# A change to a kernel

A Trainium2 kernel in raw Bass. Each change is traced through the code before it is run; then its result is given, and at the end why.

## The inputs

From the reference program:

~~~python
kernel_name = 'mk_audio_tower_d2_tok_audfeat1024_r4_10583d'
~~~

The reference program's inputs, by name, type and shape:

~~~text
x: float32 [64, 64, 256]
L0_tok_W1: float32 [1024, 256]
L0_tok_b1: float32 [256]
L0_tok_W2: float32 [256, 256]
L0_tok_b2: float32 [256]
L0_attn_w_q: float32 [256, 256]
L0_attn_w_k: float32 [256, 256]
L0_attn_w_v: float32 [256, 256]
L0_attn_w_o: float32 [256, 256]
L0_ffn_w_gate: float32 [256, 8]
L0_ffn_w_expert: float32 [256, 256]
L0_ffn_b_expert: float32 [256]
L1_attn_phazor_real: float32 [256]
L1_attn_phazor_imag: float32 [256]
L1_attn_phazor_init_real: float32 [256]
L1_attn_phazor_init_imag: float32 [256]
L1_attn_last_conv_real: float32 [256]
L1_attn_last_conv_imag: float32 [256]
L1_ffn_Wg: float32 [256, 8]
L1_ffn_W1: float32 [8, 256, 512]
L1_ffn_W2: float32 [8, 256, 512]
L1_ffn_W3: float32 [8, 512, 256]
~~~

## The kernel

This version passes the check below. Parts that the changes do not touch are left out, as marked.

~~~python
from contextlib import ExitStack
import concourse.bass as bass
from concourse import mybir
F32 = mybir.dt.float32
BF16 = mybir.dt.bfloat16
I32 = mybir.dt.int32
ALU = mybir.AluOpType
ACT = mybir.ActivationFunctionType
AX = mybir.AxisListType.X
def audio_tower_kernel(
    nc, x, W1, b1, W2, b2, w_q, w_k, w_v, w_o, w_gate, w_expert, b_expert,
    ph_re, ph_im, pi_re, pi_im, lc_re, lc_im, Wg, M1, M2, M3, out,
):
    P = 128
    B, V, T_IN = x.shape
    DM = W1.shape[1]
    CH = DM // P
# ... lines 18 to 20 left out
    TILES = NTOK // P
    TS = 4
    STEPS = TILES // TS
    SB = B // STEPS
    SN = TS * P
# ... lines 26 to 29 left out
    VW = HD + 1
# ... lines 31 to 35 left out
    EPS = 1e-5
    MAGIC = 12582912.0
    EARLY = 2 * TS
    FIRST = TILES - TS
    FULL_EARLY, FULL = ((2 * n * P - E * (P - 1) + P - 1) // P for n in (EARLY, FIRST))
# ... lines 41 to 47 left out
    HALVED = [FULL + n for n, kind in enumerate(ORDER) if kind == "T"]
# ... lines 49 to 55 left out
    xs = nc.dram_tensor("mixture_rows_in", [NTOK, DM], F32, kind="Internal").ap()
# ... lines 57 to 59 left out
    with ExitStack() as ctx:
        def sb(name, shape, dt=F32):
            return ctx.enter_context(nc.sbuf_tensor(name, shape, dt))
        def sem(name):
            return ctx.enter_context(nc.semaphore(name))
# ... lines 65 to 71 left out
        ident = sb("ident", [P, P])
# ... lines 73 to 98 left out
        H = sb("H", [P, TILES, DM])
# ... lines 100 to 102 left out
        xqT = sb("xqT", [P, CH, SN], BF16)
        oq = sb("oq", [P, TS, DM], BF16)
        oqT = sb("oqT", [P, CH, SN], BF16)
# ... lines 106 to 116 left out
        xT3 = sb("xT3", [P, CH * SN])[:]
        RT = sb("RT", [P, CH * SN])[:]
# ... lines 119 to 121 left out
        h1T = part(M1s, VX_W + STRIDE * DM, CH * SN).rearrange("p (c n) -> p c n", c=CH)
        xin = part(M3s, 0, 2 * SB * T_IN).rearrange("p (u b t) -> p u b t", u=2, b=SB)
        xr = part(M2s, 0, 2 * STRIDE * SN).rearrange("p (u r b l) -> p u r b l", u=2, r=STRIDE, b=SB)
# ... lines 125 to 127 left out
        xT = part(x1, 0, CH * SN).rearrange("p (c n) -> p c n", c=CH)
        wraw = part(KT, 0, 4 * CH * DM).rearrange("p (w n) -> p w n", w=4)
        wter = PT[:].rearrange("p a h k -> p (a h k)").bitcast(BF16).rearrange("p (w c n) -> p w c n", w=4, c=CH)
        uR = [part(ktok, u * CH * SN, CH * SN) for u in range(2)]
        uI = part(qtok, 0, CH * SN)
# ... lines 133 to 157 left out
        x4T = [m.rearrange("p (c n) -> p c n", c=CH) for m in
               [part(vtok, 0, CH * SN)] * (STEPS - 1) + [part(WT, 0, 2 * CH * SN).bitcast(F32)]]
# ... lines 160 to 167 left out
        def stats(n):
            return {k: sb(f"{k}_{n}", s) for k, s in dict(
                st=[P, TS, 6], mv=[P, TS, 2], ve=[P, TS], rstd=[P, TS], bs=[P, 2, TS], bv=[P, 2, TS], bve=[P, TS],
# ... lines 171 to 203 left out
        psum = ctx.enter_context(nc.psum_tensor("psum", [P, 8, 512], F32))
        bank = [psum[:, i, :] for i in range(8)]
        def banks(i):
            return psum[:, i:i + 2, :].rearrange("p a b -> p (a b)")
        d_w1, d_x0, d_x1, d_w2, d_b, d_att = (
            sem(n) for n in "d_w1 d_x0 d_x1 d_w2 d_b d_att".split())
        d_we, d_vec, d_moe, d_m3, d_vp = (
            sem(n) for n in "d_we d_vec d_moe d_m3 d_vp".split())
        d_xs = [sem(f"d_xs{i}") for i in range(STEPS)]
        d_fetch0, d_fetch1, d_deliver = (sem(n) for n in "d_fetch0 d_fetch1 d_deliver".split())
        v_spare_free, p_spare_rank, v_spare_hot, p_spare = (
            sem(n) for n in "v_spare_free p_spare_rank v_spare_hot p_spare".split())
        d_rows = [sem(f"d_rows{i}") for i in range(STEPS)]
        v_gate_table, v_gate_slot, p_gate_table = (
            sem(n) for n in "v_gate_table v_gate_slot p_gate_table".split())
        g_const, g_pow, g_input_im, g_turned, v_state_re, v_state_im = (
            sem(n) for n in "g_const g_pow g_input_im g_turned v_state_re v_state_im".split())
        g_decay = sem("g_decay")
        v_tile, v_dst, v_ssm_added = (sem(n) for n in "v_tile v_dst v_ssm_added".split())
        v_chain, v_ask, v_batch_in, v_xq_rows, v_batch_att, v_oq_rows = (
            sem(n) for n in "v_chain v_ask v_batch_in v_xq_rows v_batch_att v_oq_rows".split())
        v_att_added, v_norm2, v_scales, v_qk, v_less_max, v_probsT = (
            sem(n) for n in "v_att_added v_norm2 v_scales v_qk v_less_max v_probsT".split())
        v_att_rows, v_abs_sum, v_ternary, v_ssm_out, v_mask = (
            sem(n) for n in "v_att_rows v_abs_sum v_ternary v_ssm_out v_mask".split())
        v_mask2, v_slot_expert, v_exp, v_gated, v_gate_in = (
            sem(n) for n in "v_mask2 v_slot_expert v_exp v_gated v_gate_in".split())
        v_logit_gap, v_norm3_in, v_norm4_in, v_columns_read, v_hot, v_row, v_src = (
            sem(n) for n in "v_logit_gap v_norm3_in v_norm4_in v_columns_read v_hot v_row v_src".split())
        v_kept, v_ffn_added, v_ranked, v_scan_in = (sem(n) for n in "v_kept v_ffn_added v_ranked v_scan_in".split())
        v_norm1_in, v_att_scale, a_norm1, a_att_quant, a_in_quant, a_norm2 = (
            sem(n) for n in "v_norm1_in v_att_scale a_norm1 a_att_quant a_in_quant a_norm2".split())
        p_abs_sum, p_ternaryT, p_layer1, p_layer2, p_batch_in, p_xqT = (
            sem(n) for n in "p_abs_sum p_ternaryT p_layer1 p_layer2 p_batch_in p_xqT".split())
        p_qkv, p_scores, p_values, p_batch_att, p_oqT, p_proj = (
            sem(n) for n in "p_qkv p_scores p_values p_batch_att p_oqT p_proj".split())
        p_norm2T, p_expert, p_places, p_places2, p_norm3T, p_ssm_rows = (
            sem(n) for n in "p_norm2T p_expert p_places p_places2 p_norm3T p_ssm_rows".split())
        p_norm4T, p_logits, p_slotT, p_up_h, p_up_g, p_actT = (
            sem(n) for n in "p_norm4T p_logits p_slotT p_up_h p_up_g p_actT".split())
        p_down, p_table = (
            sem(n) for n in "p_down p_table".split())
        a_norm3, a_norm4, a_ternaryT, a_pad, a_hidden, a_xqT = (
            sem(n) for n in "a_norm3 a_norm4 a_ternaryT a_pad a_hidden a_xqT".split())
        a_qkv, a_exp, a_oqT, a_norm2T, a_norm3T, a_norm4T = (
            sem(n) for n in "a_qkv a_exp a_oqT a_norm2T a_norm3T a_norm4T".split())
        a_pair_gate, a_gate, a_decay, a_slotT, a_silu, a_actT = (
# ... lines 251 to 258 stand in the diff
                eng.wait_ge(s, n)
        def done(slot, lag):
# ... lines 261 to 267 stand in the diff
            i = slot - lag
            return i if 0 <= i < STEPS else None
        LAGS = range(6)
        A_LAG, B_LAG, C_LAG, D_LAG, N_LAG, S_LAG = LAGS
        SLOTS_OF_STEPS = STEPS + C_LAG
        @block.sync
        def _(sp):
            w1_v = W1.rearrange("(v s r) d -> s v r d", s=2, r=STRIDE)
            xv = x.rearrange("b v t -> v b t")
            def load_x(i):
                s_x = (d_x0, d_x1)[i % 2]
                sp.dma_start(xin[0:64, i % 2], xv[:, SB * i:SB * (i + 1), :]).then_inc(s_x, 16)
                sp.dma_start(xin[64:128, i % 2, :, 0:T_IN - STRIDE],
                             xv[:, SB * i:SB * (i + 1), STRIDE:T_IN]).then_inc(s_x, 16)
            load_x(0)
            for s in range(2):
                sp.dma_start(W1s[64 * s:64 * s + 64], w1_v[s]).then_inc(d_w1, 16)
            for n, w in enumerate((w_q, w_k, w_v, w_o)):
                sp.dma_start(wraw[:, n, :].rearrange("p (c i) -> p c i", c=CH),
                             w.rearrange("(c p) i -> p c i", p=P)).then_inc(d_att, 16)
            sp.dma_start(W2s[:], W2.rearrange("(c p) d -> p c d", p=P)).then_inc(d_w2, 16)
            load_x(1)
            sp.dma_start(WE[:, :, 0:DM], w_expert.rearrange("(c p) d -> p c d", p=P)).then_inc(d_we, 16)
            sp.dma_start(WE[:, :, DM:], w_gate.rearrange("(c p) d -> p c d", p=P)).then_inc(d_we, 16)
            sp.dma_start(Wgs[:], Wg.rearrange("(c p) d -> p c d", p=P)).then_inc(d_we, 16)
            for i in range(2, STEPS):
                sp.wait_ge(a_plane, RH)
                wait(sp, a_sorted, i - 2)
                sp.wait_ge(v_plane, (STRIDE - RH) * (i - 1))
                load_x(i)
            sp.wait_ge(g_const, 19)
            for i in range(STEPS):
                sp.wait_ge(a_qkv, TS * (i + 1))
                if i > 0:
                    sp.wait_ge(p_values, BT * i)
                for b in range(BT):
                    for t in range(TS):
                        sp.dma_start(Vx[32 * t:32 * t + 32, b, t].rearrange("k h n -> k (h n)"),
                                     vtok[32 * b:32 * b + 32, t].rearrange("k h n -> k (h n)")).then_inc(d_vp, 16)
                if i == 1:
                    sp.wait_ge(a_sorted, STEPS - 1)
                    sp.wait_ge(v_plane, (STRIDE - RH) * STEPS)
                    sp.dma_start(M3s[:], M3.rearrange("e (c p) d -> p e c d", p=P)).then_inc(d_m3, 16)
                if i == 2:
                    sp.wait_ge(p_layer1, CH * STEPS)
                    sp.dma_start(M2s[:], M2.rearrange("e (c p) h -> p e c h", p=P)).then_inc(d_moe, 16)
            sp.wait_ge(p_values, BT * STEPS)
            sp.wait_ge(p_layer2, TS * STEPS)
            sp.dma_start(M1s[:], M1.rearrange("e (c p) h -> p e c h", p=P)).then_inc(d_moe, 16)
# ... lines 317 to 323 stand in the diff
        def _(pool):
            gp = nc.gpsimd
            gp.iota(row_no[:], pattern=[[1, P]], base=0, channel_multiplier=0,
                    allow_small_or_imprecise_dtypes=True).then_inc(g_const, 1)
            for t, v in ((ident_b, 0.0), (ident, 0.0), (tri_b, 1.0), (batch_mean, 1.0 / L), (ones_e, 1.0),
                         (ones, 1.0), (ones_b, 1.0), (mhalf, -0.5), (mask2, 0.0)):
                gp.memset(t[:], v).then_inc(g_const, 1)
            gp.iota(rank_w[:], pattern=[[-1, E]], base=E, channel_multiplier=0,
                    allow_small_or_imprecise_dtypes=True).then_inc(g_const, 1)
            gp.iota(slot_no[:], pattern=[[1, SLOTS]], base=0, channel_multiplier=0,
                    allow_small_or_imprecise_dtypes=True).then_inc(g_const, 1)
            pool.wait_ge(g_const, 12)
            for t in (ident_b, ident):
                gp.affine_select(out=t[:], in_=t[:], compare_op=ALU.not_equal, fill=1.0, base=0,
                                 pattern=[[-1, P]], channel_multiplier=1).then_inc(g_const, 1)
            gp.affine_select(out=tri_b[:], in_=tri_b[:], compare_op=ALU.is_ge, fill=0.0, base=0,
                             pattern=[[1, P]], channel_multiplier=-1).then_inc(g_const, 1)
            bm = batch_mean[:].rearrange("p (a b) -> p a b", b=L)
            gp.affine_select(out=bm, in_=bm, compare_op=ALU.is_ge, fill=0.0, base=0,
                             pattern=[[-L, BT], [0, L]], channel_multiplier=1).then_inc(g_const, 1)
            pool.wait_ge(g_const, 16)
# ... lines 345 to 366 left out
            def input_im(i):
                pool.wait_ge(v_scan_in, i + 1)
                wait(pool, v_ssm_out, i)
                gp.tensor_tensor(cbl(uI), cbl(xT3), table(Wi[:]), ALU.mult).then_inc(g_input_im, 1)
            def turn_re(i):
                uRs = uR[i % 2]
# ... lines 373 to 377 left out
            for slot in range(SLOTS_OF_STEPS):
# ... lines 379 to 387 left out
                if iB is not None:
                    power(SB1["rstd"][:], SB1["ve"][:])
# ... lines 390 to 393 left out
                if iN is not None:
                    wait(pool, a_norm3, TS * iN)
                    power(SE["rstd"][:], SE["ve"][:])
# ... lines 397 to 401 left out
                if iD is not None:
                    power(SD["rstd"][:], SD["ve"][:])
# ... lines 404 to 406 left out
            def rstd_norm3(i):
                pool.wait_ge(a_norm3, TS * i)
                power(SE["rstd"][:], SE["ve"][:])
            def rstd_norm4(i):
                wait(pool, a_norm4, TS * i)
                power(SR["rstd"][:], SR["ve"][:])
# ... lines 413 to 419 left out
            power(SD["rstd"][:], SD["ve"][:])
            def fetch(j):
# ... lines 422 to 432 left out
                rows = xs[0:(EARLY if j < FULL_EARLY else FIRST) * P, :] if j < FULL else xs
                gp.indirect_dma_start(xrow[:, j % 2, :], None, rows,
# ... lines 435 to 467 left out
            for j in range(SLOTS):
                split = j - 1 in HALVED
                if split:
# ... lines 471 to 481 left out
                if split:
# ... lines 483 to 487 left out
        def _(act):
            a = nc.scalar
            def pad(i):
                act.wait_ge((d_x0, d_x1)[i % 2], 32 * (i // 2 + 1))
                a.activation(xin[64:128, i % 2, :, T_IN - STRIDE:T_IN],
                             xin[64:128, i % 2, :, T_IN - STRIDE - 1:T_IN - STRIDE].to_broadcast([64, SB, STRIDE]),
                             ACT.Copy).then_inc(a_pad, 1)
            def sort_x(i):
                act.wait_ge(a_pad, i + 1)
                if i == 0:
                    for r in range(RH):
                        a.activation(xr[:, 0, r], xin_r[:, 0, r], ACT.Copy).then_inc(a_plane, 1)
                    return
                wait(act, p_layer1, CH * (i - 1))
                a.activation(xr[:, i % 2, 0:RH], xin_r[:, i % 2, 0:RH], ACT.Copy).then_inc(a_sorted, 1)
# ... lines 503 to 520 left out
            def norm(S, i, rows, ready, signal):
                act.wait_ge(ready, i + 1)
                for t in range(TS):
                    a.activation(rows[:, t, :], H[:, TS * i + t, :], ACT.Identity, bias=S["am"][:, t:t + 1],
                                 scale=S["rstd"][:, t:t + 1]).then_inc(signal, 1)
            def att_columns(i):
                act.wait_ge(p_oqT, i + 1)
                wait(act, p_proj, TS * i)
                a.activation(oqT[:].rearrange("p c n -> p (c n)"), bank[3].bitcast(BF16), ACT.Copy).then_inc(a_oqT, 1)
            def att_quant(i):
                act.wait_ge(v_att_scale, i + 1)
                for t in range(TS):
                    r = a.activation(O[i % 2][:, t, :], O[i % 2][:, t, :], ACT.Copy, bias=MAGIC,
                                     scale=SD["s"][:, t:t + 1])
                r.then_inc(a_att_quant, 1)
            def norm2_rows(i):
                act.wait_ge(v_norm2, i + 1)
                for t in range(TS):
                    a.activation(O[i % 2][:, t, :], H[:, TS * i + t, :], ACT.Identity, bias=SD["am"][:, t:t + 1],
                                 scale=SD["rstd"][:, t:t + 1]).then_inc(a_norm2, 1)
            def norm2_columns(i):
                act.wait_ge(p_norm2T, i + 1)
                a.activation(xT.rearrange("p c n -> p (c n)"), banks(0), ACT.Copy).then_inc(a_norm2T, 1)
            def expert_rows(i, tiles=range(TS)):
                wait(act, v_ffn_added, i)
                for t in tiles:
                    act.wait_ge(p_expert, TS * i + t + 1)
                    a.activation(EO[:, t, :], bank[6 + t % 2][:, 0:DE], ACT.Copy).then_inc(a_expert, 1)
            def keys_masked(i):
                act.wait_ge(v_qk, i + 1)
                kT = ktok[:, 1, :].rearrange("p (t n k) -> p t n k", t=TS, n=DBLK)
                for h in range(2):
                    r = a.activation(KT[:, :, :, 32 * h:32 * (h + 1)], kT, ACT.Copy, scale=head_mask[:, h:h + 1])
                r.then_inc(a_k_masked, 1)
            for slot in range(SLOTS_OF_STEPS):
# ... lines 556 to 573 left out
                if together:
# ... lines 575 to 577 left out
                    for t in range(TS):
                        r = a.activation(x1[:, t, :], H[:, TS * iB + t, :], ACT.Identity, bias=nm1[:, t:t + 1],
# ... lines 580 to 588 left out
                if together:
                    act.wait_ge(v_scales, iB + 1)
                    for t in range(TS):
                        r = a.activation(x1[:, t, :], x1[:, t, :], ACT.Copy, bias=MAGIC, scale=SB1["s"][:, t:t + 1])
                    r.then_inc(a_in_quant, 1)
                def embed(i):
                    for k in range(2):
                        act.wait_ge(p_layer2, TS * i + 2 * (k + 1))
                        r = a.activation(H[:, TS * i + 2 * k:TS * i + 2 * k + 2, :].rearrange("p t d -> p (t d)"),
                                         bank[6 + k], ACT.Copy)
                    r.then_inc(a_embed, 1)
                if iA == 0:
                    embed(0)
                    for c in range(CH):
                        act.wait_ge(p_ternaryT, c + 1)
                        a.activation(WT[:, c].rearrange("p w d -> p (w d)"), bank[4 + c].bitcast(BF16), ACT.Copy
# ... lines 605 to 607 left out
                if iB is not None:
                    act.wait_ge(p_xqT, iB + 1)
                    wait(act, p_qkv, TS * iB)
                    a.activation(xqT[:].rearrange("p c n -> p (c n)"), bank[4].bitcast(BF16), ACT.Copy).then_inc(a_xqT, 1)
# ... lines 612 to 617 left out
                if iB is not None:
# ... lines 619 to 623 left out
                    for t in range(TS):
                        act.wait_ge(p_qkv, TS * iB + t + 1)
                        qk = bank[(3, 5)[t % 2]]
                        a.activation(qtok[:, t, :], qk[:, 0:DM], ACT.Copy, scale=SB1["sw"][:, 0, t:t + 1])
                        a.activation(ktok[:, 0, DM * t:DM * (t + 1)], qk[:, DM:2 * DM], ACT.Copy,
                                     scale=SB1["sw"][:, 1, t:t + 1])
                        a.activation(vtok[:, t, :, 0:HD],
                                     bank[(2, 4)[t % 2]][:, 0:DM].rearrange("p (h d) -> p h d", d=HD),
                                     ACT.Copy, scale=SB1["sw"][:, 2, t:t + 1]).then_inc(a_qkv, 1)
# ... lines 633 to 636 left out
                if iN is not None:
# ... lines 638 to 641 left out
                    wait(act, g_input_im, iN)
                    a.activation(xT3, banks(0), ACT.Copy).then_inc(a_norm3T, 1)
                if iD is not None:
                    wait(act, v_xq_rows, done(slot, B_LAG))
                    if iD >= NORM2_ACT:
                        norm2_rows(iD)
                    norm2_columns(iD)
                if iB == 3:
                    keys_masked(iB)
                if iD is not None:
                    expert_rows(iD)
                if iB is not None and not (iB == 3):
                    keys_masked(iB)
            def norm4_columns(i):
                act.wait_ge(p_norm4T, i + 1)
                wait(act, p_logits, i)
                a.activation(x4T[i].rearrange("p c n -> p (c n)"), banks(0), ACT.Copy).then_inc(a_norm4T, 1)
            def table_rows(n):
                act.wait_ge(v_hot, n + 1)
                a.activation(tables[n][:, :, :, 1, :], in_slot[n], ACT.Copy, scale=row_p[:, 0:1]).then_inc(a_part, 1)
# ... lines 662 to 673 stand in the diff
            norm4_columns(1)
            act.wait_ge(p_scores, BT * STEPS)
            norm(SE, 2, N3_of[2], v_norm3_in, a_norm3)
            norm2_rows(STEPS - 1)
            gap_exp(1, slice(0, EARLY))
            norm2_columns(STEPS - 1)
            act.wait_ge(p_norm3T, 3)
            act.wait_ge(v_state_re, 2)
            act.wait_ge(g_input_im, 2)
            a.activation(xT3, banks(4), ACT.Copy).then_inc(a_norm3T, 1)
            table_rows(0)
            expert_rows(STEPS - 1)
            def last_norm3():
                act.wait_ge(d_xs[0], 16)
                norm(SE, 3, N3_of[3], v_norm3_in, a_norm3)
            def last_norm3_columns():
                act.wait_ge(p_norm3T, STEPS)
                act.wait_ge(v_columns_read, 1)
                for c in range(CH):
                    r = a.activation(xT3[:, SN * c:SN * (c + 1)], bank[(1, 7)[c]], ACT.Copy)
# ... lines 694 to 697 left out
            def late_norm4_columns(i):
                act.wait_ge(p_norm4T, i + 1)
                act.wait_ge(p_logits, i)
                for c in range(CH):
                    r = a.activation(x4T[i][:, c, :], bank[(1, 7)[c]], ACT.Copy)
                r.then_inc(a_norm4T, 1)
            def slot_rows(j, u):
                act.wait_ge(p_slotT, j + 1)
                a.activation(xrT[:, u].rearrange("p c n -> p (c n)"), bank[0][:, 0:DM], ACT.Copy).then_inc(a_slotT, 1)
# ... lines 707 to 709 left out
            def slot_act(j, u):
                act.wait_ge(p_actT, j + 1)
                a.activation(actT[:, u].rearrange("p c n -> p (c n)"), bank[4 + u], ACT.Copy).then_inc(a_actT, 1)
            def slot_out(j):
# ... lines 714 to 721 left out
                a.activation(yrow[:, j % 4, :], bank[6][:, 0:DM], ACT.Copy, scale=gate_slot[:, COLUMN[j]:COLUMN[j] + 1]
# ... lines 723 to 759 left out
        def _(dve):
# ... lines 761 to 769 left out
            def ask(ins):
                asked[0] += 1
                ins.then_inc(v_ask, 1)
            def answered(later=0):
                dve.wait_ge(g_pow, asked[0] - later)
            def sort_x(i):
                dve.wait_ge(a_pad, i + 1)
                wait(dve, p_layer1, CH * (i - 1))
                for r in range(RH, STRIDE):
                    v.tensor_copy(xr[:, i % 2, r], xin_r[:, i % 2, r]).then_inc(v_plane, 1)
            sort_x(0)
            dve.wait_ge(g_const, 16)
            ln(v.tensor_reduce(head_sum[:], ident[:].rearrange("p (b d) -> p b d", d=HD), AX, ALU.add))
# ... lines 783 to 793 left out
            ln(v.tensor_scalar(bias3[:], hi, ident[:, 0:1], None, ALU.mult))
            own()
            ln(v.tensor_tensor(bias_rest, bias_rest, mid, ALU.subtract))
            ln(v.scalar_tensor_tensor(bias3[:], mid, ident[:, 1:2], bias3[:], ALU.mult, ALU.add))
            own()
            v.scalar_tensor_tensor(bias3[:], bias_rest, ident[:, 2:3], bias3[:], ALU.mult, ALU.add).then_inc(v_biases, 1)
# ... lines 800 to 827 left out
            ask(v.tensor_tensor(t[2], t[14], t[15], ALU.add))
# ... lines 829 to 884 left out
            def norm_stats(S, rows, written=None):
                read = []
                for t_ in range(TS):
                    if written is not None and t_ < TS - 1:
                        own(written[t_])
                    elif written is not None:
                        dve.wait_ge(*written[t_])
                    read.append(ln(v.bn_stats(S["st"][:, t_, :], rows(t_))))
                for t_ in range(TS):
                    own(read[t_])
                    ln(v.bn_aggr(S["mv"][:, t_, :], S["st"][:, t_, :]))
                own()
            def ask_rstd(S):
                ask(v.tensor_scalar(S["ve"][:], S["mv"][:, :, 1], EPS, None, ALU.add))
            def minus_mean(S, signal):
                v.scalar_tensor_tensor(S["am"][:], S["mv"][:, :, 0], -1.0, S["rstd"][:], ALU.mult, ALU.mult
                                       ).then_inc(signal, 1)
            def scales(S, rows, weights, signal, later=0):
                ln(v.tensor_reduce(S["am"][:], rows, AX, ALU.max, apply_absolute_value=True))
                answered(later)
                own()
                ln(v.tensor_tensor(S["am"][:], S["am"][:], S["rsb"][:], ALU.mult))
                own()
                ln(v.tensor_scalar(S["sa"][:], S["am"][:], 1e-5, 1.0 / 127.0, ALU.max, ALU.mult))
                own()
                inverse = ln(v.reciprocal(S["s"][:], S["sa"][:]))
                for n_, (w_, extra) in enumerate(weights):
                    ln(v.tensor_scalar(S["sw"][:, n_, :], S["sa"][:], wm[:, w_:w_ + 1], extra, ALU.mult, ALU.mult))
                own(inverse)
                v.tensor_tensor(S["s"][:], S["s"][:], S["rsb"][:], ALU.mult).then_inc(signal, 1)
# ... lines 915 to 978 left out
            def expert_part(i, tiles):
                return [ln(v.scalar_tensor_tensor(H[:, TS * i + t_, :], EO[:, t_, 0:DM], rg[:, 5, t_:t_ + 1],
                                                  H[:, TS * i + t_, :], ALU.mult, ALU.add)) for t_ in tiles]
            def expert_sum(i, added=()):
                added = list(added) + expert_part(i, range(len(added), TS - 1))
                t_ = TS - 1
                v.scalar_tensor_tensor(H[:, TS * i + t_, :], EO[:, t_, 0:DM], rg[:, 5, t_:t_ + 1], H[:, TS * i + t_, :],
                                       ALU.mult, ALU.add).then_inc(v_ffn_added, 1)
                norm_stats(SE, lambda t_: H[:, TS * i + t_, :], added + [(v_ffn_added, i + 1)])
# ... lines 988 to 994 left out
            def state_re_in(i):
                uRs = uR[i % 2]
                dve.wait_ge(a_norm3T, i + 1)
                wait(dve, p_ssm_rows, i - 1)
# ... lines 999 to 1003 left out
            def state_re_scan(i):
                uRs = uR[i % 2]
# ... lines 1006 to 1012 left out
                    dve.wait_ge(v_columns_read, i - 1)
                for c in range(CH):
                    ln(v.tensor_scalar(cbl(uI)[:, c, :, 0], cbl(uI)[:, c, :, 0], t[19][:, c:c + 1], None, ALU.add))
                own()
                v.tensor_tensor_scan(uI, RT, uI, 0.0, ALU.mult, ALU.add).then_inc(v_state_im, 1)
            def state_turn(i):
                uRs = uR[i % 2]
                if i < 2:
                    dve.wait_ge(g_turned, 2 * (i + 1))
                else:
                    state_angle(i)
                state_sum(i)
            def state_angle(i):
                uRs = uR[i % 2]
                dve.wait_ge(v_state_re, i + 1)
                ln(v.tensor_tensor(cbl(uRs), cbl(uRs), tab(CT[:, :, 0:L]), ALU.mult))
                dve.wait_ge(v_state_im, i + 1)
                ln(v.tensor_tensor(cbl(uI), cbl(uI), tab(ST[:, :, 0:L]), ALU.mult))
                own()
            def state_sum(i):
                uRs = uR[i % 2]
# ... lines 1034 to 1039 stand in the diff
                    h_ = hh[:, w * n_:w * (n_ + 1)]
                    r = v.tensor_tensor(h_, h_, r_, ALU.add)
                r.then_inc(v_ssm_added, 1)
                dve.wait_ge(v_ssm_added, i + 1)
                norm_stats(S, lambda t_: H[:, TS * i + t_, :])
                ask_rstd(S)
            def att_stats(i):
                norm_stats(SD, lambda t_: O[i % 2][:, t_, :])
                mean, var = SD["mv"][:, :, 0], SD["mv"][:, :, 1]
                ln(v.tensor_copy(SD["bs"][:, 0, :], mean))
                ln(v.tensor_tensor(SD["st"][:, :, 0], mean, mean, ALU.mult))
                own()
                v.tensor_tensor(SD["bs"][:, 1, :], SD["st"][:, :, 0], var, ALU.add).then_inc(v_batch_att, 1)
            def att_center(i, inputs=False):
                dve.wait_ge(p_batch_att, i + 1)
                copied = ln(v.tensor_copy(SD["bv"][:].rearrange("p a t -> p (a t)"), bank[3][:, 0:2 * TS]))
                mu, e2 = SD["bv"][:, 0, :], SD["bv"][:, 1, :]
                if inputs:
                    answered()
                    once = ln(v.tensor_tensor(SB1["bs"][:, 1, :], SB1["mv"][:, :, 1], SB1["rstd"][:], ALU.mult))
                own(copied)
# ... lines 1061 to 1067 left out
                if inputs:
                    v.scalar_tensor_tensor(nm1[:], SB1["mv"][:, :, 0], -1.0, SB1["rstd"][:], ALU.mult, ALU.mult
                                           ).then_inc(v_norm1_in, 1)
                own(var)
                ask(v.tensor_scalar(SD["bve"][:], e2, 0.0, EPS, ALU.max, ALU.add))
                for t_ in range(TS):
                    ln(v.tensor_scalar(O[i % 2][:, t_, :], O[i % 2][:, t_, :], mu[:, t_:t_ + 1], None, ALU.subtract))
# ... lines 1075 to 1078 left out
            def att_added(i):
                added = []
                for t_ in range(TS):
                    dve.wait_ge(p_proj, TS * i + 2 * (t_ // 2) + 2)
                    hrow = H[:, TS * i + t_, :]
                    r = v.scalar_tensor_tensor(hrow, bank[6 + t_ // 2][:, DM * (t_ % 2):DM * (t_ % 2 + 1)],
                                               SD["sw"][:, 0, t_:t_ + 1], hrow, ALU.mult, ALU.add)
                    if t_ < TS - 1:
                        added.append(ln(r))
                r.then_inc(v_att_added, 1)
                norm_stats(SD, lambda t_: H[:, TS * i + t_, :], added + [(v_att_added, i + 1)])
                ask_rstd(SD)
            def att_norm2(i):
                answered()
                if i >= NORM2_ACT:
                    minus_mean(SD, v_norm2)
                    return
                for t_ in range(TS):
                    r = v.tensor_scalar(O[i % 2][:, t_, :], H[:, TS * i + t_, :], SD["mv"][:, t_, 0:1],
                                        SD["rstd"][:, t_:t_ + 1], ALU.subtract, ALU.mult)
                r.then_inc(v_norm2, 1)
            def in_stats(i):
                dve.wait_ge(a_embed, i + 1)
                norm_stats(SB1, lambda t_: H[:, TS * i + t_, :])
# ... lines 1103 to 1111 left out
            def att_rows(i):
                dve.wait_ge(p_values, BT * (i + 1))
                wait(dve, p_norm2T, i - 1)
                HB = NH // 4
                rows = [bank[2 + k][:, 0:HB * TS * VW].rearrange("p (h t n) -> p h t n", h=HB, t=TS)
                        for k in range(4)]
                recs = [rec[:, :, HB * k:HB * (k + 1)].rearrange("p t (h a) -> p h t a", a=1) for k in range(4)]
                sums = [ln(v.reciprocal(recs[k], rows[k][:, :, :, HD:VW])) for k in range(4)]
                for k in range(4):
                    own(sums[k])
                    r = v.tensor_tensor(O[i % 2][:, :, HB * HD * k:HB * HD * (k + 1)].rearrange("p t (h d) -> p h t d", d=HD),
                                        rows[k][:, :, :, 0:HD], recs[k].to_broadcast([P, HB, TS, HD]), ALU.mult)
                r.then_inc(v_att_rows, 1)
                dve.wait_ge(v_att_rows, i + 1)
            for slot in range(SLOTS_OF_STEPS):
# ... lines 1127 to 1129 left out
                if iB is not None:
                    if iB < 2:
                        in_stats(iB)
                    def batch_var():
                        answered()
                        ln(v.tensor_tensor(SB1["bs"][:, 1, :], SB1["mv"][:, :, 1], SB1["rstd"][:], ALU.mult))
# ... lines 1136 to 1154 left out
                if iB is not None:
                    if not together:
                        mean, r_ = SB1["mv"][:, :, 0], SB1["rstd"]
                        for t_ in range(TS):
                            ln(v.tensor_scalar(x1[:, t_, :], H[:, TS * iB + t_, :], mean[:, t_:t_ + 1],
                                               r_[:, t_:t_ + 1], ALU.subtract, ALU.mult))
                    dve.wait_ge(p_batch_in, iB + 1)
                    ask(v.tensor_scalar(SB1["bve"][:], bank[2][:, 0:TS], EPS, None, ALU.add))
# ... lines 1163 to 1167 left out
                    if not together:
                        dve.wait_ge(v_scales, iB + 1)
                        for t_ in range(TS):
                            ln(v.tensor_scalar(x1[:, t_, :], x1[:, t_, :], SB1["s"][:, t_:t_ + 1], MAGIC,
# ... lines 1172 to 1247 left out
            def whole(out, counts, half, rows=P):
                own(ln(v.tensor_scalar(out, counts, half, rows * MAGIC, ALU.add, ALU.add)))
                own(ln(v.tensor_scalar(out, out, rows * MAGIC, 1.0 / rows, ALU.subtract, ALU.mult)))
            def first_slots(counts, n, ts):
# ... lines 1252 to 1286 left out
                rows = row_in_slot(0, n)
# ... lines 1288 to 1290 left out
                own(rows)
# ... lines 1292 to 1492 left out
            ssm_added(0, SR, [banks(4)])
# ... lines 1494 to 1498 left out
            ssm_added(1, SR, [banks(4)])
# ... lines 1500 to 1606 left out
            with dve.Fori(0, REST // 2) as t_:
                slot_gate(2 * t_ + FULL + 1, 0)
                slot_gate(2 * t_ + FULL + 2, 1)
        @block.tensor
        def _(pe):
            mm = nc.tensor.matmul
            tr = nc.tensor.transpose
            def keep_busy(n, z):
                for _ in range(n):
                    mm(z, ident_b[:], bias3[:].rearrange("p a d -> p (a d)"), start=True, stop=True)
            def layer1(i, c, lo=0, hi=STRIDE):
# ... lines 1618 to 1622 left out
                for n, r in list(enumerate(order))[lo:hi]:
                    if c == 0 and r >= RH:
                        pe.wait_ge(v_plane, (STRIDE - RH) * i + r - RH + 1)
                    elif c == 0 and i == 0:
                        pe.wait_ge(a_plane, r + 1)
                    elif c == 0 and r == 0:
                        pe.wait_ge(a_sorted, i)
                    last = mm(bank[6 + c], W1s[:, r, P * c:P * (c + 1)],
# ... lines 1631 to 1634 left out
            def layer2(i):
                pe.wait_ge(a_hidden, CH * (i + 1))
                if i == 0:
                    pe.wait_ge(d_w2, 16)
                    pe.wait_ge(v_biases, 1)
                for t in range(TS):
                    z = bank[6 + t // 2][:, DM * (t % 2):DM * (t % 2 + 1)]
                    for c in range(CH):
                        mm(z, h1T[:, c, P * t:P * (t + 1)], W2s[:, c, :], start=(c == 0), stop=False)
                    mm(z, ones_b[:], bias3[:, 0, :], start=False, stop=True).then_inc(p_layer2, 1)
            def scores(i, slot, batches):
# ... lines 1646 to 1648 left out
                for b in batches:
                    wait(pe, v_less_max, BT * i + b - 1)
                    for n in range(DBLK):
                        for t in range(TS):
                            last = mm(bank[b % 2][32 * t:32 * t + 32, 64 * n:64 * n + 64],
                                      QT[32 * b:32 * b + 32, t, n, :], KT[32 * b:32 * b + 32, t, n, :],
                                      start=True, stop=True)
                    last.then_inc(p_scores, 1)
            def values(i, slot, batches):
                pe.wait_ge(d_vp, 16 * BT * TS * (i + 1))
                if slot < STEPS:
                    pe.wait_ge(a_xqT, slot)
                    pe.wait_ge(v_xq_rows, slot)
                    wait(pe, a_oqT, done(slot, D_LAG))
                else:
                    wait(pe, a_qkv, TS * done(slot, B_LAG))
                pe.wait_ge(v_probsT, BT * i + batches[-1] + 1)
                for h in range(NH):
                    w = TS * VW
                    for b in batches:
                        last = mm(bank[2 + h // 4][32 * b:32 * b + 32, w * (h % 4):w * (h % 4 + 1)],
                                  PT[:, b % 2, h, :], Vx[:, b, :, h, :], start=True, stop=True)
                last.then_inc(p_values, len(batches))
            def state_rows(i, z):
                pe.wait_ge(v_ssm_out, i + 1)
                for t in range(TS):
# ... lines 1675 to 1680 stand in the diff
                    pe.wait_ge(a_norm3, TS * i + t + 1)
                    for c in range(CH):
                        last = tr(z[c][:, P * t:P * (t + 1)], N3_of[i][:, t, P * c:P * (c + 1)], ident[:])
                last.then_inc(p_norm3T, 1)
            def norm4_columns(i, z):
                for t in range(TS):
                    pe.wait_ge(a_norm4, TS * i + t + 1)
                    for c in range(CH):
                        last = tr(z[c][:, P * t:P * (t + 1)], X4[i][:, t, P * c:P * (c + 1)], ident[:])
                last.then_inc(p_norm4T, 1)
            def logits(i, z):
                pe.wait_ge(a_norm4T, i + 1)
                for t in range(TS):
                    for c in range(CH):
                        last = mm(z[:, E * t:E * (t + 1)], x4T[i][:, c, P * t:P * (t + 1)],
                                  Wgs[:, c, :], start=(c == 0), stop=(c == CH - 1))
                last.then_inc(p_logits, 1)
            def places0(i, to):
                pe.wait_ge(v_mask, i + 1)
                mk = mask_b[:]
                z = to[:, 0:TS * E].rearrange("p (t e) -> p t e", e=E)
                here = TS * i
                mm(z, tri_b[:], mk[:, here:here + TS, :], start=True, stop=False)
                for n in range(here):
                    mm(z, ones_b[:], mk[:, n:n + 1, :].to_broadcast([P, TS, E]), start=False, stop=False)
                for t in range(TS - 1):
                    last = mm(z[:, t + 1:TS, :], ones_b[:], mk[:, here + t:here + t + 1, :].to_broadcast([P, TS - 1 - t, E]),
                              start=False, stop=(t == TS - 2))
                last.then_inc(p_places, 1)
            def att_mean(i):
                pe.wait_ge(v_batch_att, i + 1)
                mm(bank[3][:, 0:2 * TS], batch_mean[:], SD["bs"][:].rearrange("p a t -> p (a t)"),
                   start=True, stop=True).then_inc(p_batch_att, 1)
            def att_columns(i):
                pe.wait_ge(v_oq_rows, i + 1)
                for c in range(CH):
                    for t in range(TS):
                        last = tr(bank[3].bitcast(BF16)[:, SN * c + P * t:SN * c + P * (t + 1)],
                                  oq[:, t, P * c:P * (c + 1)], ident_b[:])
                last.then_inc(p_oqT, 1)
            def att_proj(i):
                pe.wait_ge(a_oqT, i + 1)
                for t in range(TS):
                    for c in range(CH):
                        last = mm(bank[6 + t // 2][:, DM * (t % 2):DM * (t % 2 + 1)], oqT[:, c, P * t:P * (t + 1)],
                                  WT[:, c, 3, :], start=(c == 0), stop=(c == CH - 1))
                    last.then_inc(p_proj, 1)
            def norm2_columns(i):
                pe.wait_ge(v_norm2, i + 1)
                for t in range(TS):
                    if i >= NORM2_ACT:
                        pe.wait_ge(a_norm2, TS * (i - NORM2_ACT) + t + 1)
                    for c in range(CH):
                        last = tr(bank[c][:, P * t:P * (t + 1)], O[i % 2][:, t, P * c:P * (c + 1)], ident[:])
                last.then_inc(p_norm2T, 1)
            def expert_rows(i, tiles=range(TS)):
                pe.wait_ge(a_norm2T, i + 1)
                pe.wait_ge(v_att_added, i + 1)
                for t in tiles:
                    wait(pe, a_expert, TS * i + t - 1)
                    z = bank[6 + t % 2]
                    mm(z[:, 0:DE], xT[:, 0, P * t:P * (t + 1)], WE[:, 0, :], start=True, stop=False)
                    mm(z[:, 0:DM], ones_b[:], bias3[:, 1, :], start=False, stop=False)
                    mm(z[:, 0:DE], xT[:, 1, P * t:P * (t + 1)], WE[:, 1, :], start=False, stop=True
                       ).then_inc(p_expert, 1)
            def batch_mean_in(i, slot):
                pe.wait_ge(v_batch_in, i + 1)
                wait(pe, v_att_rows, done(slot - 1, C_LAG))
                mm(bank[2][:, 0:TS], batch_mean[:], SB1["bs"][:, 0, :], start=True, stop=True).then_inc(p_batch_in, 1)
            def in_columns(i):
# ... lines 1751 to 1753 left out
                for c in range(CH):
                    for t in range(TS):
                        last = tr(bank[4].bitcast(BF16)[:, SN * c + P * t:SN * c + P * (t + 1)],
                                  xq[:, t, P * c:P * (c + 1)], ident_b[:])
                last.then_inc(p_xqT, 1)
            def qkv(i, slot):
# ... lines 1760 to 1765 left out
                for t in range(TS):
                    wait(pe, a_qkv, TS * i + t - 1)
                    for c in range(CH):
                        mm(bank[(3, 5)[t % 2]], xqT[:, c, P * t:P * (t + 1)],
                           WT[:, c, 0:2, :].rearrange("p w d -> p (w d)"), start=(c == 0), stop=(c == CH - 1))
                    for c in range(CH):
                        last = mm(bank[(2, 4)[t % 2]][:, 0:DM], xqT[:, c, P * t:P * (t + 1)],
# ... lines 1773 to 1776 left out
            for _ in range(52):
                mm(bank[2][:, 0:P], ones_b[:], ones_b[:], start=True, stop=True)
# ... lines 1779 to 1781 left out
            mm(bank[2][:, 0:4], ones[:], wsum[:], start=True, stop=True).then_inc(p_abs_sum, 1)
# ... lines 1783 to 1883 left out
            def places2(n, lo, hi, counted, z):
# ... lines 1885 to 1887 left out
                mm(zt, tri_b[:], mask2[:, lo:lo + w, :], start=True, stop=False)
                for t in range(lo + w - 1):
                    here = max(t + 1, lo)
                    last = mm(zt[:, here - lo:w, :], ones_b[:], mask2[:, t:t + 1, :].to_broadcast([P, lo + w - here, E]),
                              start=False, stop=(t == lo + w - 2))
                last.then_inc(p_places2, 1)
            def slot_tables(n, tiles, width, z):
                pe.wait_ge(a_part, n + 1)
                pe.wait_ge(v_tile, n + 1)
                for t in range(tiles):
                    pe.wait_ge(v_row, (STEPS - 1 if n == 2 else 0) + t // TS + 1)
                    for k in range(2):
                        last = mm(z[:, 0:2 * width], in_row[t // TS][:, k, t % TS, :],
                                  tables[n][:, k, t].rearrange("p w a -> p (w a)"),
                                  start=(t == 0 and k == 0), stop=(t == tiles - 1 and k == 1))
                last.then_inc(p_table, 1)
            def gate_columns(n, tiles, width, z):
                pe.wait_ge(v_gate_table, n + 1)
                for t in range(tiles):
                    for k in range(2):
                        last = mm(z[:, 0:3 * width], in_row[t // TS][:, k, t % TS, :],
                                  gate_table[n][:, k, t].rearrange("p w a -> p (w a)"),
                                  start=(t == 0 and k == 0), stop=(t == tiles - 1 and k == 1))
                last.then_inc(p_gate_table, 1)
            def spare_ranks(z):
                pe.wait_ge(v_src, 3)
                pe.wait_ge(v_spare_free, 1)
                mm(z, tri_b[:], spare_free, start=True, stop=True).then_inc(p_spare_rank, 1)
            def spare_rows(z):
                pe.wait_ge(v_gate_slot, 3)
                pe.wait_ge(v_spare_hot, 1)
                for e in range(E):
                    r = mm(z[:, e:e + 1], spare_hot[:, e, :], spare_no[:], start=True, stop=True)
# ... lines 1921 to 1927 stand in the diff
            pe.wait_ge(v_ssm_added, 1)
# ... lines 1929 to 1935 stand in the diff
            keep_busy(4, bank[2])
            logits(0, bank[2])
            keep_busy(12, bank[7])
            att_columns(last)
            norm4_columns(1, bank[0:2])
            pe.wait_ge(v_kept, 3)
# ... lines 1942 to 1947 stand in the diff
            norm2_columns(last)
            pe.wait_ge(v_att_added, STEPS)
            keep_busy(4, bank[6])
            expert_rows(last, range(0, 1))
            keep_busy(4, bank[7])
            slot_tables(0, EARLY, FULL_EARLY, bank[3])
            expert_rows(last, range(1, TS))
            pe.wait_ge(a_norm2T, STEPS)
            pe.wait_ge(a_norm3T, 3)
            pe.wait_ge(v_slot_expert, 1)
            pe.wait_ge(d_moe, 32)
            pe.wait_ge(d_m3, 16)
            slot_in = (d_fetch0, d_fetch1)
            def slot_rows(j, u, loads):
                pe.wait_ge(slot_in[u], loads)
                if isinstance(j, int) and j == 0:
                    pe.wait_ge(a_norm4T, 2)
                else:
                    pe.wait_ge(a_slotT, j)
                for c in range(CH):
                    last = tr(bank[0][:, P * c:P * (c + 1)], xrow[:, u, P * c:P * (c + 1)], ident[:])
# ... lines 1969 to 1975 left out
            def slot_up(j, u):
                parts = experts(j)
                pe.wait_ge(a_slotT, j + 1)
                for w, z, signal in ((M1s, bank[2], p_up_h), (M2s, bank[3], p_up_g)):
                    for c in range(CH):
                        for rows, e in parts:
                            last = mm(z[rows, :], xrT[:, u, c, rows], w[:, e, c, :].rearrange("p a h -> p (a h)"),
                                      start=(c == 0), stop=(c == CH - 1))
                    last.then_inc(signal, 1)
            def slot_act(j, u):
# ... lines 1986 to 1988 left out
                for c in range(HC):
                    last = tr(bank[4 + u][:, P * c:P * (c + 1)], sil[:, u, P * c:P * (c + 1)], ident[:])
                last.then_inc(p_actT, 1)
            def slot_down(j, u):
# ... lines 1993 to 1996 left out
                for c in range(HC):
                    for rows, e in parts:
                        last = mm(bank[6][rows, 0:DM], actT[:, u, c, rows], M3s[:, e, c, :].rearrange("p a d -> p (a d)"),
# ... lines 2000 to 2013 left out
            def behind_up(j):
                if j == 0:
                    pe.wait_ge(v_gate_slot, 1)
                    pe.wait_ge(a_expert, TS * STEPS)
                    state_rows(2, late)
                if j == 1:
                    pe.wait_ge(v_ssm_added, 3)
# ... lines 2021 to 2030 left out
                if j == 8:
                    pe.wait_ge(v_src, 2)
                    state_rows(3, late)
                if j == 10:
                    pe.wait_ge(v_ssm_added, STEPS)
# ... lines 2036 to 2097 left out
~~~

## The check

Each version is built for the chip and then run in the instruction-level simulator with its race detector on. The run must end, and the outputs must be finite and agree with the reference within bounds. A version can fail by a data race, a semaphore race, a deadlock, NaN or inf, wrong values, a read of memory that it has not written, or a refusal by the build. The simulator fills memory that was never written with NaN and refuses most reads of bytes that still belong to an earlier tile.

## Change 1, to the kernel above

~~~diff
--- before.py
+++ after.py
@@ -251,8 +251,8 @@
             sem(n) for n in "a_pair_gate a_gate a_decay a_slotT a_silu a_actT".split())
         a_slot_out, a_embed, a_expert, a_k_masked, a_part = (
             sem(n) for n in "a_slot_out a_embed a_expert a_k_masked a_part".split())
-        a_sorted, v_biases, a_plane, v_plane = (
-            sem(n) for n in "a_sorted v_biases a_plane v_plane".split())
+        a_sorted, v_biases, a_plane, v_plane, a_ssm_rows = (
+            sem(n) for n in "a_sorted v_biases a_plane v_plane a_ssm_rows".split())
         block = ctx.enter_context(nc.Block())
         def wait(eng, s, n):
             if n > 0:
@@ -261,7 +261,7 @@
             return max(0, min(STEPS, slot - lag + 1))
         def together_of(i):
             return i - (D_LAG - B_LAG) + 1
-        NORM2_ACT = 2
+        NORM2_ACT = 1
         def delivered(j):
             return 16 * (j + 1 + sum(h <= j for h in HALVED))
         def step_of(slot, lag):
@@ -317,7 +317,10 @@
             for i in range(STEPS):
                 sp.wait_ge(a_norm4, TS * (i + 1))
                 sp.dma_start(xs_tiles[:, TS * i:TS * (i + 1), :], X4[i]).then_inc(d_xs[i], 16)
-                sp.wait_ge(v_ssm_added, i + 1)
+                if i < 2:
+                    sp.wait_ge(a_ssm_rows, i + 1)
+                else:
+                    sp.wait_ge(v_ssm_added, i + 1)
                 sp.dma_start(out_tiles[:, TS * i:TS * (i + 1), :], H[:, TS * i:TS * (i + 1), :]).then_inc(d_rows[i], 16)
             sp.wait_ge(d_deliver, delivered(SLOTS - 1))
         @block.gpsimd
@@ -662,12 +665,20 @@
             def gap_exp(n, ts):
                 act.wait_ge(v_logit_gap, n)
                 a.activation(rs[:, 4, ts], rs[:, 3, ts], ACT.Exp).then_inc(a_pair_gate, 1)
+            def ssm_rows(i):
+                act.wait_ge(p_ssm_rows, i + 1)
+                a.activation(H[:, TS * i:TS * (i + 1), :].rearrange("p t d -> p (t d)"), banks(4), ACT.Copy
+                             ).then_inc(a_ssm_rows, 1)
+            ssm_rows(0)
             gate_exp(2)
             act.wait_ge(v_probsT, BT * STEPS)
+            act.wait_ge(a_ssm_rows, 1)
             norm(SR, 0, X4[0], v_norm4_in, a_norm4)
             act.wait_ge(d_vp, 16 * BT * TS * STEPS)
             norm4_columns(0)
+            ssm_rows(1)
             att_quant(STEPS - 1)
+            act.wait_ge(a_ssm_rows, 2)
             act.wait_ge(p_values, BT * STEPS)
             norm(SR, 1, X4[1], v_norm4_in, a_norm4)
             att_columns(STEPS - 1)
@@ -1034,6 +1045,12 @@
                 v.tensor_tensor(uRs, uRs, uI, ALU.add).then_inc(v_ssm_out, 1)
             def ssm_added(i, S, rows):
                 dve.wait_ge(p_ssm_rows, i + 1)
+                if i < 2:
+                    norm_stats(S, lambda t_: bank[4 + t_ // 2][:, DM * (t_ % 2):DM * (t_ % 2 + 1)])
+                    v.tensor_scalar(S["ve"][:], S["mv"][:, :, 1], EPS, None, ALU.add).then_inc(v_ssm_added, 1)
+                    dve.wait_ge(v_ssm_added, i + 1)
+                    ask(v.tensor_scalar(S["ve"][:], S["ve"][:], 1.0, None, ALU.mult))
+                    return
                 hh = H[:, TS * i:TS * (i + 1), :].rearrange("p t d -> p (t d)")
                 w = TS * DM // len(rows)
                 for n_, r_ in enumerate(rows):
@@ -1675,6 +1692,19 @@
                     for c in range(CH):
                         last = tr(z[t // 2][:, DM * (t % 2) + P * c:DM * (t % 2) + P * (c + 1)],
                                   uR[i % 2][:, SN * c + P * t:SN * c + P * (t + 1)], ident[:])
+                last.then_inc(p_ssm_rows, 1)
+            def state_added(i, z):
+                def rows(t):
+                    return z[t // 2][:, DM * (t % 2):DM * (t % 2 + 1)]
+                for k in range(2):
+                    for t in (k, k + 2):
+                        mm(rows(t), ident[:], H[:, TS * i + t, :], start=True, stop=False)
+                    if k == 0:
+                        pe.wait_ge(v_ssm_out, i + 1)
+                    for t in (k, k + 2):
+                        for c in range(CH):
+                            last = mm(rows(t)[:, P * c:P * (c + 1)], uR[i % 2][:, SN * c + P * t:SN * c + P * (t + 1)],
+                                      ident[:], start=False, stop=(c == CH - 1))
                 last.then_inc(p_ssm_rows, 1)
             def norm3_columns(i, z):
                 for t in range(TS):
@@ -1921,7 +1951,8 @@
                 r.then_inc(p_spare, 1)
             last = STEPS - 1
             pe.wait_ge(v_att_rows, STEPS)
-            state_rows(0, bank[4:6])
+            pe.wait_ge(v_ffn_added, 1)
+            state_added(0, bank[4:6])
             att_mean(last)
             pe.wait_ge(a_expert, TS * last)
             keep_busy(10, bank[2])
@@ -1929,7 +1960,8 @@
             keep_busy(10, bank[2])
             places0(2, bank[6])
             pe.wait_ge(v_ssm_added, 1)
-            state_rows(1, bank[4:6])
+            pe.wait_ge(a_ssm_rows, 1)
+            state_added(1, bank[4:6])
             pe.wait_ge(a_norm3T, 2)
             pe.wait_ge(a_norm2T, last)
             norm4_columns(0, bank[0:2])
@@ -1942,6 +1974,7 @@
             att_proj(last)
             logits(1, bank[2][:, E * TS:])
             pe.wait_ge(v_ssm_added, 2)
+            pe.wait_ge(a_ssm_rows, 2)
             keep_busy(8, bank[4])
             norm3_columns(2, bank[4:6])
             places2(0, 0, EARLY, 1, bank[2])
~~~

### Trace

1. The hunks in order.
 - New semaphore `a_ssm_rows`.
 - `NORM2_ACT` goes from 2 to 1, so the norm2 rows of step 1 move from VectorE to ScalarE; this touches `O[1]`, `SD["am"]`, `SD["rstd"]`, `v_norm2` and `a_norm2`.
 - The output DMA of steps 0 and 1 waits `a_ssm_rows` instead of `v_ssm_added`.
 - ScalarE gains `ssm_rows(0)` and `ssm_rows(1)`: banks 4 and 5 into `H`, with two waits.
 - `ssm_added` for i < 2 takes statistics from banks 4 and 5 and no longer writes `H`.
 - New `state_added` on TensorE forms `H` plus the state in PSUM.
 - Its two calls get waits on `v_ffn_added` and `a_ssm_rows`; a later reuse of bank 4 waits `a_ssm_rows` 2.

2. Arithmetic of `state_added`. DM is 256 and CH is 2, since `bank[6 + t // 2][:, DM * (t % 2):...]` fills a 512-column bank. `mm(rows(t), ident[:], H[:, TS * i + t, :], start=True, ...)` gives `ident.T @ H = H` over 256 columns. The next products have lhsT = `uR[...]` (channels by tokens) and rhs = `ident`, so they give the transposed state at columns P*c, added to `H`. The shapes are [128,256] and [128,128]. `ident` is F32 and complete at `g_const` 16 or later, and `H` is F32. The sum is the one formerly made by `tensor_tensor(h_, h_, r_, ALU.add)`.

3. Could a second `start=True` wipe an open group? The Trainium skill's PSUM page says that such a matmul clears the bits of its whole bank. For k=0 the groups are t=0 (bank 4, columns 0:256) and t=2 (bank 5, columns 0:256): one per bank. Their c=0 and c=1 products finish before k=1 opens t=1 and t=3 in the upper halves. Cleared bits leave finished data intact, and no further product adds to t=0 or t=2. Each c product lands on 128 columns whose bits the `H` product has set, so it accumulates.

4. The banks before the first write. `state_added(0)` writes banks 4 and 5 before its `v_ssm_out` wait, where `state_rows` waited first. `pe.wait_ge(v_att_rows, STEPS)` stands just ahead and covers VectorE's reads of banks 2 to 5 for the last attention step; that step's `values` came after the qkv evacuations. For i=1, `v_ssm_added` 1 covers VectorE's `bn_stats` reads and `a_ssm_rows` 1 covers ScalarE's copy. Later, `keep_busy(8, bank[4])` stands behind both semaphores at 2. The bank reuse closes.

5. `H` as a new TensorE operand. For i=0, `v_ffn_added` 1 is incremented on the last tile of `expert_sum(0)`, behind the other tiles on strict-FIFO VectorE. For i=1 there is no `v_ffn_added` 2. Is it implied? `v_ssm_added` 1 comes from `ssm_added(0)`, after the VectorE slot loop. That loop has STEPS + 2 = 6 slots, and step 1 reaches lag N (4) in slot 5, so `expert_sum(1)` should belong to the loop and precede that increment. Its call line is left out; nothing printed contradicts this.

6. The write of `H` by ScalarE. `ssm_rows` waits `p_ssm_rows` i+1, on the last product, and PE matmuls complete in program order, so every PE read of old `H` is over. VectorE no longer writes `H` there. `norm(SR, 0, ...)` waits `a_ssm_rows` 1 and `norm(SR, 1, ...)` waits 2, closing the same-engine read after write. The DMA of rows 0 to 3 waits 1, and of rows 4 to 7 waits 2; steps 2 and 3 keep `v_ssm_added`.

7. Statistics. `norm_stats(S, lambda t_: bank[4 + t_ // 2]...)` reads fp32 PSUM with one tensor input, which VectorE may do. It ends with `own()`. The first `tensor_scalar` writes `ve` and increments `v_ssm_added`; VectorE waits for it, then multiplies by 1.0 and increments `v_ask` through `ask`. `v_ssm_added` thus still counts one per step and follows the bank reads. Each of these two semaphores is incremented only by VectorE's compute instructions, so no ambiguous count arises.

8. Do ScalarE and VectorE meet in banks 4 and 5? Both are released by `p_ssm_rows` i+1, and nothing orders `banks(4)` in `ssm_rows` against `bn_stats`. Both only read. The PSUM page says that a ScalarE read beside a VectorE read of one bank and quadrant raises a collision on silicon. As a memory race, two reads of the same bytes have no conflicting write, and every write to these banks is ordered (step 4). This stays open only as to whether the check counts a pair of reads; the printed lines do not settle it.

9. Deadlock around the new ScalarE waits. `ssm_rows(0)` needs `v_att_rows` 4, `v_ffn_added` 1 and `v_ssm_out` 1, then TensorE. These are early states; whether VectorE needs `gate_exp(2)` ahead of any of them lies in left-out lines. `ssm_rows(1)` stands after `norm4_columns(0)`, whose transposes TensorE issues after `state_added(1)`, so `p_ssm_rows` 2 is already met when ScalarE arrives. Then `att_quant(3)` releases `att_columns(last)`, which TensorE issues later. No cycle shows.

10. `NORM2_ACT = 1`, i=1. VectorE runs `minus_mean` with one `v_norm2` increment, keeping the count at 2 for i=1. ScalarE's `norm2_rows(1)` waits for it and increments `a_norm2` 1 to 4; TensorE waits `TS * (1 - 1) + t + 1`, so 1 to 4. For i=2 it waits 5 to 8, for i=3 9 to 12, and ScalarE supplies 12 in all, the last four from `norm2_rows(STEPS - 1)`. Correct.

11. Is `SD["am"]` or `O[1]` overwritten while ScalarE reads or writes it? `att_rows(3)` waits `p_norm2T` 2 before rewriting `O[1]`, and `p_norm2T` 2 follows `a_norm2` 4, which ends the ScalarE work of step 1. The next `scales` on `SD` is for step 2; its place relative to that wait is left out. In slot 4, `norm2_rows(1)` sits directly before `norm2_columns(1)` on ScalarE, so TensorE needs ScalarE only slightly earlier than before. ScalarE reads `banks(0)` for norm3 ahead of it, which fits TensorE reaching norm2 after qkv.

12. Weighing. No missing write-side wait, wrong count or wrong address shows. The riskiest new access is the copy of banks 4 and 5 into `H`: its write side is closed by `act.wait_ge(p_ssm_rows, i + 1)`, and the bank's reuse by `pe.wait_ge(a_ssm_rows, 1)` and its successor. The unordered pair of reads in step 8 is the main doubt and would appear as a bank conflict. The forecast is a pass, with that reservation.

Verdict before the run: it passes the check (chance of passing: 62 in 100).

### Result

The version failed with a data race.

~~~text
PsumBankConflict: PSUM bank conflict (core 0): Activation READ(psum) and the earlier DVE READ(psum) both use PSUM bank 4, partitions 0-31, and nothing orders them: the earlier instruction is DVE instruction #494 and engine Activation is only synchronized with DVE instructions through #478.
Prior Instruction I-2276 : DVE BNStats out=[dt.float32@st_in_set+6:[[24, 128], [1, 6]]] in=[dt.float32@psum_set+2304:[[4096, 128], [1, 256]]]  update:S[v_chain]++1
Current Instruction I-962 : ACT Activation wait:S[p_ssm_rows]>=1 out=[dt.float32@H_set:[[4096, 128], [1, 1024]]] in=[dt.float32@psum_set+2048:[[4096, 128], [1, 1024]], 0, 1, 0] func=ActivationFunctionType.Copy  update:S[a_ssm_rows]++1
~~~

## Trying a fix

Step 8: `ssm_rows(0)` (I-962) and BNStats (I-2276, DVE #494) both read bank 4; Activation is synchronized only through #478. ScalarE must wait for `v_ssm_added` i+1. Moving both copies before their norms, already behind `v_norm4_in`, avoids blocking `gate_exp(2)` or `att_quant(STEPS - 1)`; step 1 has the same slip.

~~~diff
--- before.py
+++ after.py
@@ -668,15 +668,16 @@
             def ssm_rows(i):
                 act.wait_ge(p_ssm_rows, i + 1)
+                act.wait_ge(v_ssm_added, i + 1)
                 a.activation(H[:, TS * i:TS * (i + 1), :].rearrange("p t d -> p (t d)"), banks(4), ACT.Copy
                              ).then_inc(a_ssm_rows, 1)
-            ssm_rows(0)
             gate_exp(2)
             act.wait_ge(v_probsT, BT * STEPS)
+            ssm_rows(0)
             act.wait_ge(a_ssm_rows, 1)
             norm(SR, 0, X4[0], v_norm4_in, a_norm4)
             act.wait_ge(d_vp, 16 * BT * TS * STEPS)
             norm4_columns(0)
+            att_quant(STEPS - 1)
             ssm_rows(1)
-            att_quant(STEPS - 1)
             act.wait_ge(a_ssm_rows, 2)
             act.wait_ge(p_values, BT * STEPS)
~~~

`v_ssm_added` rises only after all bank reads of that step have completed, so both copies become ordered behind `bn_stats`. No count changes. The new risk is a cycle: TensorE now holds `state_added(1)` until ScalarE has passed `gate_exp(2)`, whose VectorE input lies in left-out lines but likely precedes `ssm_added(1)`. A hidden fault around `NORM2_ACT` also remains possible. A pass is more likely than not. Chance of passing: 77 in 100.

The patched version passed the check.

The run bears out the patch as a whole. By the code, `act.wait_ge(v_ssm_added, i + 1)` is enough to cure the fault: each copy now follows the `bn_stats` reads of its step. The message named only the copy of step 0; that step 1 had the same fault is read from the code. The patched version was not run on a chip. It gives up any overlap of copy and statistics. The two moves were not tested alone; that the old places would have blocked `gate_exp(2)` or `att_quant(STEPS - 1)` is a guess at left-out lines.

## Why change 1 failed

The rule is in the Trainium skill's PSUM page: two engines may not access one bank and quadrant at once, two reads included. The common wait on `p_ssm_rows` orders both readers after TensorE, and neither after the other.

On a chip, reads overlapping in time would raise `PSUM_COLLISION` and mostly return wrong data, by that page; whether these two would overlap is not run.

Before the change, only VectorE was printed reading these banks for the rows of steps 0 and 1.

The trace in hindsight. Step 8 went wrong. It found the exact pair, cited the page's statement that a ScalarE read beside a VectorE read collides, and yet left the finding open after noting "Both only read." It allowed that the check might follow the ordinary notion of a memory race, in which two reads do not conflict. The PSUM page includes reads against reads, and the two printed waits on `p_ssm_rows` give no order between the engines. That sufficed for a forecast of a bank conflict. Step 12 closed only the write side of the copy and the bank's reuse; it kept the pair of reads as its main doubt and still forecast a pass.

Step 9 argued about deadlock with `p_ssm_rows` as the condition for the copies and with their old places. In the patched version each copy also waits for `v_ssm_added`, the first stands after `gate_exp(2)` and the second after `att_quant(STEPS - 1)`, so that argument would have to be redone; the run ended without a deadlock. The failing run tests nothing beyond its stop, and the patched version passed with the other waits kept.

To carry over. When a change gives a PSUM bank a second reading engine, look for an order between the two readers, by a semaphore from one to the other or through a third engine: a shared wait on the producing matmul gives none, and two reads of one bank and quadrant conflict when nothing orders them.
